# A change to a kernel

A Trainium2 kernel in raw Bass. Each change is traced through the code before it is run; then its result is given, and at the end why.

## The inputs

From the reference program:

~~~python
kernel_name = 'mk_conv_preact_d2_conv_nchw128_4916a9'
~~~

The reference program's inputs, by name, type and shape:

~~~text
x: float32 [8, 128, 256, 256]
L0_conv_w_c1: float32 [128, 512]
L0_conv_b_c1: float32 [128]
L0_conv_bn1_g: float32 [128]
L0_conv_bn1_b: float32 [128]
L0_conv_dw_w: float32 [128, 1, 3, 3]
L0_conv_dw_b: float32 [128]
L0_conv_gn_g: float32 [128]
L0_conv_gn_b: float32 [128]
L0_conv_pw1_w: float32 [128, 128]
L0_conv_pw1_b: float32 [128]
L0_conv_pw2_w: float32 [128, 128]
L0_conv_pw2_b: float32 [128]
L0_conv_w_c2: float32 [512, 128]
L0_conv_b_c2: float32 [512]
L0_conv_bn2_g: float32 [512]
L0_conv_bn2_b: float32 [512]
L1_conv_kernel: float32 [4, 4]
~~~

## The kernel

This version passes the check below. Parts that the changes do not touch are left out, as marked.

~~~python
import numpy as np
import concourse.bass as bass
from concourse import mybir
from contextlib import ExitStack
F32 = mybir.dt.float32
F32R = mybir.dt.float32r
BF16 = mybir.dt.bfloat16
ALU = mybir.AluOpType
ACT = mybir.ActivationFunctionType
AX = mybir.AxisListType
B, C, H, W = 8, 128, 256, 256
HW = H * W
# ... lines 13 to 17 left out
BANK = 512
TAPS = 9
BN_W = 6
V_BC1, V_BN1G, V_BN1B, V_DWB, V_GNG, V_GNB, V_PW1B, V_PW2B = range(8)
V_BC2, V_BN2G, V_BN2B, V_DWW = 8, 12, 16, 20
V_ALL = V_DWW + TAPS
# ... lines 24 to 30 left out
K_QM = K_M48 + 48
# ... lines 32 to 52 left out
class Chain:
    def __init__(self, engine, semaphore, base=0):
        self.engine, self.semaphore, self.base, self.n = engine, semaphore, base, 0
    def link(self, instruction):
        self.n += 1
        instruction.then_inc(self.semaphore, 1)
        self.engine.wait_ge(self.semaphore, self.base + self.n)
def build(nc, x, vec, wc1, pw1, pw2, wc2, kern, halo_k, const, out):
# ... lines 61 to 63 left out
    with ExitStack() as keep:
        def sbk(name, shape, dt=F32):
            return keep.enter_context(nc.sbuf_tensor(name, shape, dt))
        V = sbk("vectors", [128, V_ALL])
# ... lines 68 to 74 left out
        keepers = dict(sem=sem, V=V, KR=KR, neg_half=neg_half,
                       x_gmean=x_gmean, x_cmean=x_cmean, z_sum=z_sum, z_sq=z_sq)
        phase_conv1(nc, keepers, x, vec, wc1, kern, halo_k, const, z_d)
        K = sbk("constants", [128, K_ALL])
        n128 = sbk("mean_over_channels", [128, 128])
        quarter = sbk("quarter", [128, 128])
        gram = sbk("gram", [128, C + 1])
        keepers.update(K=K, n128=n128, quarter=quarter, gram=gram)
# ... lines 83 to 94 left out
STR = 4
AGAIN = CH1 - RES
ZP = 6
# ... lines 98 to 114 left out
STREAM = [item for item in numbered(LOAD_ORDER) if item[0] != "a"]
# ... lines 116 to 118 left out
def phase_conv1(nc, kp, x, vec, wc1, kern, halo_k, const, z_d):
    V = kp["V"]
    CW = ROWS1 * W
    ZW = CW // 4
    with ExitStack() as ctx:
        sb = lambda name, shape, dt=F32: ctx.enter_context(nc.sbuf_tensor(name, shape, dt))
        ps = lambda name, shape: ctx.enter_context(nc.psum_tensor(name, shape, F32))
# ... lines 126 to 141 left out
        bias = sb("z_bias", [128, 1])
        zp = [ps(f"z_psum{i}", [128, ZW]) for i in range(ZP)]
        small = ps("small1", [128, 4])
# ... lines 145 to 165 left out
        def wait_loaded(engine, b, kind, i, last):
            if kind == "a":
                engine.wait_ge(s_home[i], b * 16 + 16)
                return
            if last:
                at = i
                engine.wait_ge(s_flow[at % STR], (FILLS0 + (B - 1) * FILLS + at // STR + 1) * 16)
            else:
                at = STREAM_AT[(kind, i)]
                batch = b if kind == "r" else b - 1
                engine.wait_ge(s_flow[at % STR], batch * (FILLS * 16) + (FILLS0 + at // STR + 1) * 16)
        @block.sync
        def _(sp):
            for dst, src in ((g4[:], const[:, K_G4:K_G4 + C]), (V[:], vec), (w_sub, wc1), (kp["KR"][:], kern)):
                sp.dma_start(dst, src).then_inc(s_const, 16)
            def fetch(b, kind, i, slot):
                dst, done = (home[:, i, :], s_home[i]) if kind == "a" else (flow[:, slot, :], s_flow[slot])
# ... lines 183 to 194 left out
            def body(b, first):
                nxt = b + 1
                now = nxt - 1
                for kind, i in numbered(LOAD_ORDER):
                    into, less = (now, 0) if kind == "r" else (nxt, 1)
# ... lines 200 to 204 left out
                    if at >= STR:
                        before = STREAM[at - STR]
                        wait_taken(into, less - (before[0] == "s"), *before)
                    elif first:
                        wait_taken(into, less, *flowing[at - STR])
                    else:
                        before = STREAM[at - STR]
                        wait_taken(into, less + (before[0] != "s"), *before)
# ... lines 213 to 216 left out
            for i in range(AGAIN):
                if i >= STR:
                    wait_taken(B - 1, 0, "r", i - STR)
                else:
                    before = STREAM[i - STR]
                    wait_taken(B - 1, before[0] != "s", *before)
# ... lines 223 to 231 left out
        def _(dve):
            dve.wait_ge(s_const, 16 * 4)
            pair = w_sub.rearrange("p (a b) o -> p a b o", b=2)
            nc.vector.tensor_tensor(t_ab[:, 0:2, :], pair[:, :, 0, :], pair[:, :, 1, :], ALU.add).then_inc(s_prep, 1)
# ... lines 236 to 239 left out
            nc.vector.tensor_tensor(wp[:, :, 0, :], tp[:, :, 0, :], tp[:, :, 1, :], ALU.add).then_inc(s_prep, 1)
# ... lines 241 to 244 left out
            def count(b, q, prologue):
# ... lines 246 to 252 left out
                for k in range(CW // BANK):
                    piece = (home if kind == "a" else flow)[:, at, k * BANK:(k + 1) * BANK]
                    ins = nc.vector.bn_stats(stats[:, q * (CW // BANK) + k, :], piece)
                ins.then_inc(s_stat, 1)
            def fold(b):
# ... lines 258 to 266 left out
                ch.link(nc.vector.scalar_tensor_tensor(d[:], d[:], d[:], mv[:, 1:2], ALU.mult, ALU.add))
# ... lines 268 to 270 left out
                nc.vector.tensor_scalar(ve[:], small[:, 1:2], EPS, None, ALU.add).then_inc(s_ve, 1)
# ... lines 272 to 275 left out
                nc.vector.tensor_scalar(bias[:], small[:, 2:3], -1.0, None, ALU.mult).then_inc(s_bias, 1)
                assert ch.n == LINKS1
            for q in range(CH1):
                count(0, q, True)
            with dve.Fori(0, B - 1) as b:
                fold(b)
                for q in range(CH1):
                    count(b + 1, q, False)
            fold(B - 1)
        @block.tensor
        def _(pe):
            pe.wait_ge(s_const, 16 * 4)
            def body(b, last):
# ... lines 289 to 293 left out
                for p in range(4):
                    ins = nc.tensor.matmul(small[:, 2:3], w_f[:, p, :], negb[:], start=(p == 0), stop=(p == 3))
                ins.then_inc(s_bmm, 1)
                for q, (kind, i) in enumerate(CONVS):
# ... lines 298 to 302 left out
                    for half in range(ZW // BANK):
                        rows = slice(half * 4, half * 4 + 4)
                        for p in range(4):
                            ins = nc.tensor.matmul(zp[q % ZP][:, half * BANK:(half + 1) * BANK],
                                                   w_f[:, p, :], px[:, p // 2, p % 2, rows, :],
                                                   start=(p == 0), stop=(p == 3))
                    ins.then_inc(s_conv, 1)
# ... lines 310 to 313 left out
        def _(act):
# ... lines 315 to 317 left out
            with act.Fori(0, B) as b:
                act.wait_ge(s_bias, b + 1)
                for q, (kind, i) in enumerate(CONVS):
                    act.wait_ge(s_conv, b * CH1 + q + 1)
                    act.wait_ge(s_zst[q % ZT], b * 16 * (CH1 // ZT) + 16 * (q // ZT + 1))
                    nc.scalar.activation(zt[:, q % ZT, :], zp[q % ZP][:], ACT.Identity, bias=bias[:],
                                         accum_out=kp["z_sum"][:, bass.ds(b * CH1 + q, 1)]).then_inc(s_evac, 1)
                    act.wait_ge(s_evac, b * CH1 + q + 1)
                    nc.scalar.activation(zp[q % ZP][:], zp[q % ZP][:], ACT.Square, bias=bias[:],
                                         accum_out=kp["z_sq"][:, bass.ds(b * CH1 + q, 1)]).then_inc(s_sq, 1)
                    chunk = chunk_of(kind, i)
                    act.dma_start(zv[bass.ds(b, 1), :, chunk * ZW:(chunk + 1) * ZW].rearrange("b c n -> c (b n)"),
                                  zt[:, q % ZT, :]).then_inc(s_zst[q % ZT], 16)
            for i in range(ZT):
                act.wait_ge(s_zst[i], 16 + 16 * B * CH1 // ZT)
R2 = 8
UNIT2 = R2 * W2
HALF = BANK
STEPS = H2 // R2
ALL2 = B * STEPS
# ... lines 338 to 344 stand in the diff
LAG_TAPS = 2
LAG_STATS = 3
# ... lines 347 to 357 stand in the diff
for unit in range(ALL2):
    DVE_BEFORE.append(DVE_BEFORE[-1] + split_of(unit)[1])
    ACT_BEFORE.append(ACT_BEFORE[-1] + split_of(unit)[2])
    ADD_BEFORE.append(ADD_BEFORE[-1] + split_of(unit)[2] - 1)
PRODUCTS = [(e, n) for e in range(ALL2) for n in range(split_of(e)[2])]
def phase_mix(nc, kp, pw1, pw2, const, z_d, u_d):
    K, V, n128, neg_half = kp["K"], kp["V"], kp["n128"], kp["neg_half"]
    gram = kp["gram"]
    with ExitStack() as ctx:
        sb = lambda name, shape, dt=F32: ctx.enter_context(nc.sbuf_tensor(name, shape, dt))
        ps = lambda name, shape: ctx.enter_context(nc.psum_tensor(name, shape, F32))
        sem = kp["sem"]
        ring = sb("h_ring", [128, R2 * RING + 2, W2 + 2])
        o_buf = sb("depthwise_out", [128, O_SLOTS, UNIT2])
        z_in = sb("z_in", [128, LOADED, UNIT2])
        h_in = sb("h_in", [128, LOADED, UNIT2])
        diag = sb("tap_diagonals", [128, PE_MOST, C])
# ... lines 375 to 381 stand in the diff
        bst = sb("o_stats", [128, HALVES, BN_W])
        mv = sb("o_mean_var", [128, 2])
        waiter = sb("waiter2", [128, 1])
        t = sb("small_columns", [128, 10])
# ... lines 386 to 394 stand in the diff
        s_id = sem("identity_loaded")
        s_zero = sem("ring_edges_zeroed")
        s_fill = sem("gap_rows_zeroed")
        s_lk = sem("vector_link2")
        s_lk_tap = sem("tap_link")
        s_lk_ln = sem("layer_norm_link")
        s_pow = sem("pow_wanted2")
        s_rs = sem("rstd_ready2")
        s_bn1 = sem("bn1_ready")
        s_z = [sem(f"z_loaded{i}") for i in range(LOADED)]
        s_h = sem("h_rows_ready")
        s_hst = [sem(f"h_stored{i}") for i in range(8)]
        s_hin = [sem(f"h_loaded{i}") for i in range(LOADED)]
        s_dw = sem("dw_psum_ready")
        s_pr = sem("tap_products_ready")
        s_add = sem("tap_products_added")
        s_oo = sem("depthwise_complete")
        s_o = sem("o_stats_done")
        s_lnm = sem("ln_columns_ready")
        s_lna = sem("ln_average_ready")
        s_ln = sem("pw1_folded_ready")
        s_lnb = sem("pw1_bias_product")
        s_b1 = sem("pw1_bias_ready")
        s_p1 = sem("pw1_ready")
        s_g1 = sem("gelu1_ready")
        s_p2 = sem("pw2_ready")
        s_u = sem("u_ready")
        s_tr = sem("u_transposed_psum")
        s_ut = sem("u_transposed_sbuf")
        s_gm = sem("gram_half_done")
        s_gacc = sem("gram_added")
        s_ust = [sem(f"u_stored{i}") for i in range(LOADED)]
        zv = z_d.rearrange("c b n -> b c n")
        uv = u_d.rearrange("c b n -> b c n")
        block = ctx.enter_context(nc.Block())
        def place_of(e):
            return e // STEPS * (STEPS + 1) + e % STEPS
        def last_reader(at):
# ... lines 433 to 438 stand in the diff
            b, j = divmod(at - RING, STEPS + 1)
            if j < STEPS:
                e = b * STEPS + j
                engine.wait_ge(s_hst[e % 8], 16 * (e // 8 + 1))
        def tap(k, e, first=0, rows=R2):
            kh, kw = k // 3, k % 3
            r = place_of(e) % RING * R2 + kh + first
            return ring[:, r:r + rows, kw:kw + W2]
        def rows_of(e):
            r = 1 + place_of(e) % RING * R2
            return ring[:, r:r + R2, 1:1 + W2]
        def wait_rows(engine, e):
            if e % STEPS == STEPS - 1:
                engine.wait_ge(s_h, e + 1)
# ... lines 453 to 460 stand in the diff
        def _(sp):
            sp.dma_start(K[:, 0:C], const[:, 0:C]).then_inc(s_id, 16)
            def part(d, e):
                b, j = divmod(e, STEPS)
                return d[b, :, j * UNIT2:(j + 1) * UNIT2]
            def load_z(e):
                if e >= LOADED:
                    sp.wait_ge(s_h, e - LOADED + 1)
                sp.dma_start(z_in[:, e % LOADED, :], part(zv, e)).then_inc(s_z[e % LOADED], 16)
            def store_h(e):
                sp.wait_ge(s_h, e + 1)
# ... lines 472 to 482 stand in the diff
            sp.dma_start(w1[:], pw1).then_inc(s_w, 16)
            sp.dma_start(w2[:], pw2).then_inc(s_w, 16)
            sp.dma_start(K[:, C:], const[:, C:]).then_inc(s_w, 16)
            for p in range(ALL2 + LEAVE + 1):
                l = p - LEAVE
                if p + 2 < ALL2:
                    load_z(p + 2)
                if 0 <= p - 1 < ALL2:
                    store_h(p - 1)
                if 0 <= l + 2 < ALL2:
                    load_h(l + 2)
                if 0 <= l - 1:
                    store_u(l - 1)
            sp.wait_ge(s_w, 48)
            for i in range(LOADED):
                sp.wait_ge(s_ust[i], 16 * len(range(i, ALL2, LOADED)))
        @block.gpsimd
        def _(pool):
            pool.memset(ring[:, 0:1, :], 0.0).then_inc(s_zero, 1)
            pool.memset(ring[:, 1:R2 * RING + 2, 0:W2 + 2:W2 + 1], 0.0).then_inc(s_zero, 1)
            pool.memset(u_tr[:, :, :, C:C + 1], 1.0).then_inc(s_zero, 1)
            pool.memset(n128[:], 1.0 / C).then_inc(s_zero, 1)
            pool.memset(kp["quarter"][:], 1.0 / GRP).then_inc(s_zero, 1)
            def gap(b):
                at = b * (STEPS + 1) + STEPS
                wait_place(pool, at)
                r = 1 + at % RING * R2
                if at % RING == 0:
                    pool.memset(ring[:, R2 * RING + 1, :], 0.0)
                if at % RING == RING - 1:
                    pool.memset(ring[:, 0, :], 0.0)
                pool.memset(ring[:, r:r + R2:R2 - 1, :], 0.0).then_inc(s_fill, 1)
            def power(n):
                pool.wait_ge(s_pow, n)
                nc.gpsimd.tensor_tensor(t[:, 3:4], t[:, 2:3], neg_half[:, 0:1], ALU.pow).then_inc(s_rs, 1)
            def sum_products(e, n):
                first = products[:, ACT_BEFORE[e] % PR_SLOTS, :]
                pool.wait_ge(s_pr, ACT_BEFORE[e] + n + 1)
                if n > 1:
                    pool.wait_ge(s_add, ADD_BEFORE[e] + n - 1)
                nc.gpsimd.tensor_tensor(first, first, products[:, (ACT_BEFORE[e] + n) % PR_SLOTS, :],
                                        ALU.add).then_inc(s_add, 1)
            power(1)
            for e in range(ALL2):
# ... lines 527 to 536 stand in the diff
                nc.gpsimd.tensor_tensor(o, o, products[:, ACT_BEFORE[e] % PR_SLOTS, :], ALU.add).then_inc(s_oo, 1)
            power(B + 1)
        @block.vector
        def _(dve):
            N = float(B * HW2)
            lk = Chain(dve, s_lk)
            lk.link(nc.vector.memset(gram[:], 0.0))
            lk.link(nc.vector.reduce_sum(t[:, 0:1], kp["z_sum"][:], AX.X))
            lk.link(nc.vector.reduce_sum(t[:, 1:2], kp["z_sq"][:], AX.X))
            lk.link(nc.vector.tensor_scalar(t[:, 0:2], t[:, 0:2], 1.0 / N, None, ALU.mult))
            lk.link(nc.vector.tensor_tensor(t[:, 4:5], t[:, 0:1], t[:, 0:1], ALU.mult))
            lk.link(nc.vector.tensor_tensor(t[:, 4:5], t[:, 1:2], t[:, 4:5], ALU.subtract))
            nc.vector.tensor_scalar(t[:, 2:3], t[:, 4:5], EPS, None, ALU.add).then_inc(s_pow, 1)
            lk.link(nc.vector.tensor_tensor(t[:, 5:6], t[:, 0:1], V[:, V_BC1:V_BC1 + 1], ALU.add))
            lk.link(nc.vector.tensor_tensor(t[:, 6:7], V[:, V_BC1:V_BC1 + 1], t[:, 5:6], ALU.subtract))
            dve.wait_ge(s_rs, 1)
            lk.link(nc.vector.tensor_tensor(bn1_a[:], t[:, 3:4], V[:, V_BN1G:V_BN1G + 1], ALU.mult))
            nc.vector.scalar_tensor_tensor(bn1_d[:], t[:, 6:7], bn1_a[:], V[:, V_BN1B:V_BN1B + 1],
                                           ALU.mult, ALU.add).then_inc(s_bn1, 1)
            dve.wait_ge(s_id, 16)
            for k in range(PE_MOST):
# ... lines 558 to 588 stand in the diff
                nc.vector.memset(waiter[:], 0.0)
                ln.link(nc.vector.bn_aggr(mv[:], bst[:].rearrange("p a b -> p (a b)")))
                ln.link(nc.vector.tensor_tensor(t[:, 0:1], mv[:, 0:1], V[:, V_DWB:V_DWB + 1], ALU.add))
                nc.vector.scalar_tensor_tensor(t[:, 1:2], t[:, 0:1], t[:, 0:1], mv[:, 1:2],
# ... lines 593 to 600 stand in the diff
            def norm_fold(b):
                if b == 0:
                    dve.wait_ge(s_w, 48)
                dve.wait_ge(s_rs, b + 2)
                ln.link(nc.vector.tensor_tensor(t[:, 6:7], t[:, 3:4], V[:, V_GNG:V_GNG + 1], ALU.mult))
                ln.link(nc.vector.tensor_scalar(w1f[:, b % 2, :], w1[:], t[:, 6:7], None, ALU.mult))
                nc.vector.scalar_tensor_tensor(t[:, 7:8], t[:, 8:9], t[:, 6:7], V[:, V_GNB:V_GNB + 1],
                                               ALU.mult, ALU.add).then_inc(s_ln, 1)
            def norm_bias(b):
                dve.wait_ge(s_lnb, b + 1)
                nc.vector.tensor_tensor(b1[:, b % 2:b % 2 + 1], tr_p[:, 0:1], V[:, V_PW1B:V_PW1B + 1],
                                        ALU.add).then_inc(s_b1, 1)
            def add_gram(b):
                dve.wait_ge(s_gm, (b + 1) * HALVES)
# ... lines 615 to 692 stand in the diff
                    pe.wait_ge(s_gacc, m // HALVES)
                for q in range(4):
                    ins = nc.tensor.matmul(g_p[:, 0:C + 1], u_tr[:, m % 2, q, 0:C], u_tr[:, m % 2, q, :],
# ... lines 696 to 728 stand in the diff
            act.wait_ge(s_zero, 2)
            def gelu_first(e):
                act.wait_ge(s_z[e % LOADED], 16 * (e // LOADED + 1))
                at = place_of(e)
                wait_place(act, at)
                rows = by_rows(z_in[:, e % LOADED, :])
                if at % RING == RING - 1:
                    nc.scalar.activation(ring[:, 0, 1:1 + W2], rows[:, R2 - 1, :], ACT.Gelu,
                                         scale=bn1_a[:], bias=bn1_d[:])
                if at % RING == 0 and at > 0:
# ... lines 739 to 754 stand in the diff
                nc.scalar.activation(u_tr[:, m % 2, :, 0:C], tr_p[:].rearrange("p (q c) -> p q c", c=C),
                                     ACT.Copy).then_inc(s_ut, 1)
            def tap_product(e, n):
                if n == 0:
                    wait_rows(act, e)
                i = ACT_BEFORE[e] + n
                if i >= PR_SLOTS:
                    e0, n0 = PRODUCTS[i - PR_SLOTS]
                    if n0 == 0:
                        act.wait_ge(s_oo, e0 + 1)
                    else:
                        act.wait_ge(s_add, ADD_BEFORE[e0] + n0)
                k = TAPS - split_of(e)[2] + n
# ... lines 768 to 789 stand in the diff
XW = ROWS3 * W
XS = 4
US = 4
YS = 8
KS = 4
AHEAD3 = 2
LAG_SPLIT = 3
LAG_BLUR = 4
LAG_LOAD = AHEAD3 + 1
LAG_STORE = AHEAD3 + LAG_BLUR + 1
LAG_SEAM = LAG_STORE + 2
PADW = W + 4
QUAD = 4
NQ = NG // QUAD
LINKS_GN = 7
FIRST, SECOND, MIDDLE, DRAIN, END = range(5)
def group_at(b, phase, k, lag):
# ... lines 807 to 809 left out
def phase_tail(nc, kp, wc2, x, u_d, y_d, out):
    K, V, neg_half, gram, quarter = kp["K"], kp["V"], kp["neg_half"], kp["gram"], kp["quarter"]
# ... lines 812 to 814 left out
    with ExitStack() as ctx:
        sb = lambda name, shape, dt=F32: ctx.enter_context(nc.sbuf_tensor(name, shape, dt))
        ps = lambda name, shape: ctx.enter_context(nc.psum_tensor(name, shape, F32))
# ... lines 818 to 826 left out
        u_t = sb("u_in", [128, US, UW])
# ... lines 828 to 854 left out
        cv = [ps(f"conv2_psum{s}", [128, BANK]) for s in range(4)]
        bl = [ps(f"blur_psum{t}", [128, GRP, W]) for t in range(2)]
        small = cv[2]
        s_w = sem("conv2_weights_loaded")
# ... lines 859 to 866 left out
        s_u = [sem(f"u_in_loaded{i}") for i in range(US)]
# ... lines 868 to 902 left out
        def phases(engine, body):
            body(0, FIRST)
            body(1, SECOND)
            with engine.Fori(2, B) as b:
# ... lines 907 to 910 left out
        def _(sp):
            sp.dma_start(w[:], wc2).then_inc(s_w, 16)
            def load_unit(b, k):
                sp.wait_ge(s_sq, b * UNITS + k + 1)
                sp.dma_start(u_t[:, k % US, :],
                             uv[bass.ds(b, 1), :, k * UW:(k + 1) * UW].rearrange("b c n -> c (b n)")
                             ).then_inc(s_u[k % US], 16)
# ... lines 918 to 921 left out
            def load_group(b, k):
# ... lines 923 to 928 left out
                slot = g % YS
                sp.wait_ge(s_st[slot], b * (32 * NG // YS) - 32 * NG // YS + 32 * (g // YS) + 32)
                for t in range(2):
                    sp.dma_start(y_t[:, slot, t], yr[bass.ds(n * GRP, GRP), t * 128:(t + 1) * 128, :].rearrange(
                        "c p w -> p c w")).then_inc(s_in[slot], 16)
# ... lines 934 to 970 left out
        def _(pool):
            for y in (y_hi, y_lo):
                for cols in (slice(0, 2), slice(2 + W, PADW)):
                    pool.memset(y[:, :, :, cols].bitcast(F32), 0.0).then_inc(s_set, 1)
            for y in (seam_hi, seam_lo):
                for cols in (slice(0, 2), slice(2 + W, PADW)):
# ... lines 977 to 979 left out
            def rests(b, phase, k):
# ... lines 981 to 987 left out
                for t in range(2):
                    part = slice(t * GRP, (t + 1) * GRP)
# ... lines 990 to 1005 left out
        def _(dve):
# ... lines 1007 to 1022 left out
            b2 = V[:, V_BC2:V_BC2 + 4]
            lk.link(nc.vector.tensor_tensor(t4[:, 0, :], cv[3][:, 0:4], b2, ALU.add))
            nc.vector.tensor_scalar(t4[:, 1, :], cv[3][:, 4:8], EPS, None, ALU.add).then_inc(s_v, 1)
            lk.link(nc.vector.tensor_tensor(t4[:, 3, :], b2, t4[:, 0, :], ALU.subtract))
            for kw in range(4):
                for kh in range(4):
                    for to, first, cols in ((band, K_TM, 128), (sband, K_SM, 48)):
# ... lines 1030 to 1034 left out
                        else:
                            lk.link(nc.vector.scalar_tensor_tensor(to[:, kw, :], mask, scalar, to[:, kw, :],
                                                                   ALU.mult, ALU.add))
# ... lines 1038 to 1041 left out
            nc.vector.tensor_scalar(d_t[:, 4 * C:8 * C], band_lo[:].bitcast(F32).rearrange("p k m -> p (k m)"), 0.0, None,
                                    ALU.not_equal, ALU.add, accum_out=rest_n[:]).then_inc(s_v, 1)
            dve.wait_ge(s_rs, 1)
            lk.link(nc.vector.tensor_tensor(bn2_a[:], t4[:, 2, :], V[:, V_BN2G:V_BN2G + 4], ALU.mult))
            lk.link(nc.vector.tensor_tensor(t4[:, 4, :], t4[:, 3, :], bn2_a[:], ALU.mult))
            nc.vector.tensor_tensor(bn2_d[:], t4[:, 4, :], V[:, V_BN2B:V_BN2B + 4], ALU.add).then_inc(s_bn2, 1)
            dve.wait_ge(s_p, 5)
            nc.vector.tensor_copy(rest_i[:], cv[0][0:1, 0:1]).then_inc(s_ready, 1)
            def pairs(b, k):
                for p in range(2):
                    dve.wait_ge(s_ge, b * (4 * UNITS) + 4 * k + 2 * p + 2 + 4)
                    for m, op in enumerate((ALU.add, ALU.subtract)):
                        ins = nc.vector.tensor_tensor(sums_t[:, 2 * m + p, :], g_t[:, k % 2, p, :], cv[2 * p + 1][:], op)
                    ins.then_inc(s_s1, 1)
            def quads(b, k):
# ... lines 1057 to 1059 left out
                for e, op in enumerate((ALU.add, ALU.subtract)):
                    ins = nc.vector.tensor_tensor(dv[:, :, e], sv[:, :, 0], sv[:, :, 1], op)
                ins.then_inc(s_s2, 1)
            def residual(b, k):
                i = k % XS
                dve.wait_ge(s_x[i], b * (16 * UNITS // XS) + 16 * (k // XS) + 16)
                dve.wait_ge(s_s2, b * UNITS + k + 1)
                nc.vector.scalar_tensor_tensor(x_t[:, i, :], d_t[:], 0.5, x_t[:, i, :],
                                               ALU.mult, ALU.add).then_inc(s_y, 1)
            def take(b, k, t):
# ... lines 1070 to 1072 left out
                nc.vector.scalar_tensor_tensor(y_t[:, g % YS, t], bl[t][:], rs_b[:, bass.ds(n, 1)],
                                               y_t[:, g % YS, t], ALU.mult, ALU.add).then_inc(s_ev, 1)
            def take_seam(b, k):
# ... lines 1076 to 1079 left out
                nc.vector.scalar_tensor_tensor(keep_t[:, q % KS, :], small[0:48, 0:W], rs_s[:, bass.ds(at, 1)],
                                               keep_t[:, q % KS, :], ALU.mult, ALU.add).then_inc(s_sev, 1)
            def body(b, phase):
# ... lines 1083 to 1085 left out
                for k in range(LAG_BLUR if phase == END else UNITS):
                    if phase <= MIDDLE:
                        pairs(b, k)
                    if done and k == 1:
# ... lines 1090 to 1094 left out
                        gl.link(nc.vector.scalar_tensor_tensor(st[:, 2:3], st[:, 0:1], 2.0 / NCH, st[:, 1:2],
                                                               ALU.mult, ALU.add))
# ... lines 1097 to 1099 left out
                    if done and k == 2:
                        dve.wait_ge(s_grs, b)
                        dve.wait_ge(s_gl, b * LINKS_GN)
                        for j, col in enumerate((9, 8)):
                            nc.vector.tensor_scalar(spread[:, j, :], K[:, K_GM:K_GM + NG], st[:, col:col + 1],
                                                    None, ALU.mult)
                            ins = nc.vector.tensor_scalar(spread_s[:, j, :], K[:, K_QM:K_QM + NQ], st[:, col:col + 1],
                                                          None, ALU.mult)
                        ins.then_inc(s_gsp, 1)
                    if phase <= MIDDLE:
                        quads(b, k)
                        residual(b, k)
                    if done and k == 1:
# ... lines 1113 to 1115 left out
                        nc.vector.scalar_tensor_tensor(st[:, 7:8], small[:, 1:2], EPS, st[:, 6:7],
                                                       ALU.add, ALU.subtract).then_inc(s_gve, 1)
# ... lines 1118 to 1135 left out
        def _(pe):
            pe.wait_ge(s_w, 16)
# ... lines 1138 to 1144 left out
            for s in range(4):
                nc.tensor.matmul(cv[3][:, s:s + 1], w[:, s * C:(s + 1) * C], mean_u[:], start=True, stop=True)
                ins = nc.tensor.matmul(cv[3][:, 4 + s:5 + s], prod[:, s * C:(s + 1) * C], ones[:], start=True, stop=True)
            ins.then_inc(s_p, 1)
# ... lines 1149 to 1154 left out
            def convolve(b, phase, k):
                pe.wait_ge(s_u[k % US], b * (16 * UNITS // US) + 16 * (k // US) + 16)
                for s in range(4):
# ... lines 1158 to 1168 left out
                    nc.tensor.matmul(cv[s][:], w[:, s * C:(s + 1) * C], u_t[:, k % US, :],
                                     start=True, stop=True).then_inc(s_mm, 1)
            def blur(b, k, t, products):
# ... lines 1172 to 1177 left out
                for m, (wt, y) in enumerate(products):
                    if m == 1:
                        pe.wait_ge(s_lo, 2 * at + t + 1)
                    for kw in range(4):
                        for c in range(2):
                            ch = t * GRP + 2 * c
                            ins = nc.tensor.matmul(bl[t][:, 2 * c:2 * c + 2, :], wt[:, kw, :],
# ... lines 1185 to 1187 left out
                ins.then_inc(s_t, 1)
            def seam(b, phase, k, products):
# ... lines 1190 to 1199 left out
                for m, (wt, y) in enumerate(products):
                    for kw in range(4):
                        ins = nc.tensor.matmul(small[0:48, 0:W], wt[:, kw, :], y[:, kw:kw + W],
                                               start=(m == 0 and kw == 0),
                                               stop=(m == len(products) - 1 and kw == 3))
                ins.then_inc(s_smm, 1)
# ... lines 1206 to 1247 left out
        def _(act):
# ... lines 1249 to 1258 left out
            def gelus(b, k):
                act.wait_ge(s_s1, b * (2 * UNITS) + 2 * k + 2)
                for s in range(4):
# ... lines 1262 to 1264 left out
                    nc.scalar.activation(to, cv[s][:], ACT.Gelu, scale=bn2_a[:, s:s + 1],
                                         bias=bn2_d[:, s:s + 1], **more).then_inc(s_ge, 1)
            def finish(b, k):
# ... lines 1268 to 1272 left out
                nc.scalar.activation(junk[:], x_t[:, i, :], ACT.Square, bias=neg_gm[:, bass.ds(b, 1)],
                                     accum_out=y_sq[:, bass.ds(b, 1), k]).then_inc(s_sq, 1)
            def split(b, phase, k):
# ... lines 1276 to 1278 left out
                slot = g % YS
                act.wait_ge(s_in[slot], b * (32 * NG // YS) - 32 * NG // YS + 32 * (g // YS) + 32)
# ... lines 1281 to 1286 left out
                src = y_t[:, slot].rearrange("p t c w -> p (t c) w")
                nc.scalar.activation(y_hi[:, h, :, 2:2 + W], src, ACT.Identity,
                                     bias=nm_b[:, bass.ds(n, 1)]).then_inc(s_hi, 1)
                nc.scalar.activation(y_c[:], src, ACT.Identity,
                                     bias=nm_b[:, bass.ds(n, 1)]).then_inc(s_c, 1)
            def split_seam(b, phase, k):
# ... lines 1293 to 1297 left out
                nc.scalar.activation(seam_hi[:, 2:2 + W], seam_t[:, q % 2, :], ACT.Identity,
                                     bias=nm_s[:, bass.ds(at, 1)]).then_inc(s_shi, 1)
                nc.scalar.activation(seam_c[:], seam_t[:, q % 2, :], ACT.Identity,
                                     bias=nm_s[:, bass.ds(at, 1)]).then_inc(s_sc, 1)
# ... lines 1302 to 1355 left out
~~~

## The check

Each version is built for the chip and then run in the instruction-level simulator with its race detector on. The run must end, and the outputs must be finite and agree with the reference within bounds. A version can fail by a data race, a semaphore race, a deadlock, NaN or inf, wrong values, a read of memory that it has not written, or a refusal by the build. The simulator fills memory that was never written with NaN and refuses most reads of bytes that still belong to an earlier tile.

## Change 1, to the kernel above

~~~diff
--- before.py
+++ after.py
@@ -338,7 +338,7 @@
 HALVES = 2 * STEPS
 RING = 6
 O_SLOTS = 19
-PR_SLOTS = 6
+PR_SLOTS = 7
 LOADED = 3
 LEAVE = 21
 ALONE = LEAVE - 2
@@ -347,11 +347,11 @@
 LAG_COLUMNS = LAG_STATS - 1
 LAG_NORM = LAG_COLUMNS + 1
 LAG_BIAS = LAG_NORM + 1
-FIRST_TAPS = (3, 3, 3)
-STEADY_TAPS = (1, 4, 4)
-PE_MOST = max(FIRST_TAPS[0], STEADY_TAPS[0])
+FIRST_TAPS = ((4, 3, 2), (3, 4, 2))
+STEADY_TAPS = ((1, 5, 3), (1, 4, 4), (2, 4, 3), (1, 4, 4))
+PE_MOST = 4
 def split_of(e):
-    return FIRST_TAPS if e < ALONE else STEADY_TAPS
+    return FIRST_TAPS[e % 2] if e < ALONE else STEADY_TAPS[e % 4]
 DVE_BEFORE = [0]
 ACT_BEFORE = [0]
 ADD_BEFORE = [0]
@@ -375,7 +375,7 @@
         w1 = sb("pw1_weights", [128, C])
         w1f = sb("pw1_folded", [128, 2, C])
         w2 = sb("pw2_weights", [128, C])
-        v_t = sb("gelu1_out", [128, 2, UNIT2])
+        v_t = sb("gelu1_out", [128, 2, HALF])
         products = sb("tap_products", [128, PR_SLOTS, UNIT2])
         u_t = sb("u_tile", [128, LOADED, UNIT2])
         u_tr = sb("u_transposed", [128, 2, 4, C + 1])
@@ -386,9 +386,9 @@
         bn1_a = sb("bn1_scale", [128, 1])
         bn1_d = sb("bn1_shift", [128, 1])
         b1 = sb("pw1_bias", [128, 2])
-        dw_p = ps("dw_psum", [128, UNIT2])
-        p1_p = ps("pw1_psum", [128, UNIT2])
-        p2_p = ps("pw2_psum", [128, UNIT2])
+        dw_p = [ps(f"dw_psum{i}", [128, UNIT2]) for i in range(2)]
+        p1_p = ps("pw1_psum", [128, HALF])
+        p2_p = ps("pw2_psum", [128, HALF])
         tr_p = ps("transpose_psum", [128, BANK])
         g_p = ps("gram_psum", [128, BANK])
         s_w = sem("pw_weights_loaded")
@@ -433,6 +433,8 @@
             b, j = divmod(at, STEPS + 1)
             return b * STEPS + min(j + 1, STEPS - 1) if j < STEPS else min((b + 1) * STEPS, ALL2 - 1)
         def wait_place(engine, at):
+            if at == RING - 1:
+                engine.wait_ge(s_oo, 1)
             if at < RING:
                 return
             engine.wait_ge(s_oo, last_reader(at - RING) + 1)
@@ -453,8 +455,6 @@
                 engine.wait_ge(s_fill, e // STEPS + 1)
             else:
                 engine.wait_ge(s_h, e + 2)
-        def tap_psum(e):
-            return p2_p if e < ALONE and e % 2 == 1 else dw_p
         def by_rows(flat):
             return flat.rearrange("p (r c) -> p r c", c=W2)
         @block.sync
@@ -472,11 +472,11 @@
                 sp.dma_start(by_rows(part(zv, e)), rows_of(e)).then_inc(s_hst[e % 8], 16)
             def load_h(l):
                 if l >= LOADED:
-                    sp.wait_ge(s_u, l - LOADED + 1)
+                    sp.wait_ge(s_u, 2 * (l - LOADED + 1))
                 sp.wait_ge(s_hst[l % 8], 16 * (l // 8 + 1))
                 sp.dma_start(h_in[:, l % LOADED, :], part(zv, l)).then_inc(s_hin[l % LOADED], 16)
             def store_u(l):
-                sp.wait_ge(s_u, l + 1)
+                sp.wait_ge(s_u, 2 * l + 2)
                 sp.dma_start(part(uv, l), u_t[:, l % LOADED, :]).then_inc(s_ust[l % LOADED], 16)
             load_z(0)
             load_z(1)
@@ -527,10 +527,10 @@
                 b, j = divmod(e, STEPS)
                 if j == STEPS - 4:
                     gap(b)
+                if j == 1 and b >= 1:
+                    power(b + 1)
                 for n in range(1, split_of(e)[2]):
                     sum_products(e, n)
-                    if n == 1 and j == 1 and b >= 1:
-                        power(b + 1)
                 pool.wait_ge(s_add, ADD_BEFORE[e + 1])
                 pool.wait_ge(s_lk_tap, DVE_BEFORE[e + 1])
                 o = o_buf[:, e % O_SLOTS, :]
@@ -558,31 +558,32 @@
                 nc.vector.tensor_scalar(diag[:, k, :], K[:, K_ID:K_ID + C], V[:, V_DWW + k:V_DWW + k + 1],
                                         None, ALU.mult).then_inc(s_bn1, 1)
             taps = Chain(dve, s_lk_tap)
-            def residual(l):
+            def residual(m):
+                l, half = divmod(m, 2)
                 slot = l % LOADED
-                dve.wait_ge(s_p2, l + 1)
+                at = slice(half * HALF, (half + 1) * HALF)
+                dve.wait_ge(s_p2, m + 1)
                 dve.wait_ge(s_hin[slot], 16 * (l // LOADED + 1))
                 if l >= LOADED:
                     dve.wait_ge(s_ust[slot], 16 * (l // LOADED))
                     dve.wait_ge(s_tr, 2 * (l - LOADED) + 2)
-                nc.vector.scalar_tensor_tensor(u_t[:, slot, :], p2_p[:], V[:, V_PW2B:V_PW2B + 1],
-                                               h_in[:, slot, :], ALU.add, ALU.add).then_inc(s_u, 1)
+                nc.vector.scalar_tensor_tensor(u_t[:, slot, at], p2_p[:], V[:, V_PW2B:V_PW2B + 1],
+                                               h_in[:, slot, at], ALU.add, ALU.add).then_inc(s_u, 1)
             def add_tap(e, n):
                 on_pe, on_dve, _ = split_of(e)
                 if n == 0:
                     dve.wait_ge(s_dw, 2 * e + 2)
                 if n == on_dve - 1 and e >= O_SLOTS:
-                    dve.wait_ge(s_p1, e - O_SLOTS + 1)
-                acc = tap_psum(e)[:]
+                    dve.wait_ge(s_p1, 2 * (e - O_SLOTS) + 2)
+                acc = dw_p[e % 2][:]
                 to = o_buf[:, e % O_SLOTS, :] if n == on_dve - 1 else acc
                 k = on_pe + n
                 taps.link(nc.vector.scalar_tensor_tensor(by_rows(to), tap(k, e), V[:, V_DWW + k:V_DWW + k + 1],
                                                          by_rows(acc), ALU.mult, ALU.add))
-            def statistics(e):
+            def statistics(e, half):
                 dve.wait_ge(s_oo, e + 1)
-                for half in range(2):
-                    nc.vector.bn_stats(bst[:, 2 * e % HALVES + half, :],
-                                       o_buf[:, e % O_SLOTS, half * HALF:(half + 1) * HALF]).then_inc(s_o, 1)
+                nc.vector.bn_stats(bst[:, 2 * e % HALVES + half, :],
+                                   o_buf[:, e % O_SLOTS, half * HALF:(half + 1) * HALF]).then_inc(s_o, 1)
             ln = Chain(dve, s_lk_ln)
             def norm_columns(b):
                 dve.wait_ge(s_o, (b + 1) * HALVES)
@@ -593,8 +594,8 @@
                                                ALU.mult, ALU.add).then_inc(s_lnm, 1)
             def norm_variance(b):
                 dve.wait_ge(s_lna, b + 1)
-                ln.link(nc.vector.tensor_copy(t[:, 4:5], p1_p[:, 0:1]))
-                ln.link(nc.vector.scalar_tensor_tensor(t[:, 5:6], t[:, 4:5], t[:, 4:5], p1_p[:, 1:2],
+                ln.link(nc.vector.tensor_copy(t[:, 4:5], tr_p[:, 0:1]))
+                ln.link(nc.vector.scalar_tensor_tensor(t[:, 5:6], t[:, 4:5], t[:, 4:5], tr_p[:, 1:2],
                                                        ALU.mult, ALU.subtract))
                 nc.vector.tensor_scalar(t[:, 2:3], t[:, 5:6], -1.0, EPS, ALU.mult, ALU.add).then_inc(s_pow, 1)
                 ln.link(nc.vector.tensor_tensor(t[:, 8:9], V[:, V_DWB:V_DWB + 1], t[:, 4:5], ALU.subtract))
@@ -615,78 +616,73 @@
                 nc.vector.tensor_tensor(gram[:], gram[:], g_p[:, 0:C + 1], ALU.add).then_inc(s_gacc, 1)
                 dve.wait_ge(s_gacc, b + 1)
             for p in range(LAG_TAPS, ALL2 + LEAVE + 2):
-                l, e = p - LEAVE, p - LAG_TAPS
+                l, e, f = p - LEAVE, p - LAG_TAPS, p - LAG_STATS
                 b, j = divmod(p, STEPS)
-                tapping = e < ALL2
-                if j == LAG_BIAS and 1 <= b <= B:
-                    norm_bias(b - 1)
-                if 0 <= l < ALL2:
-                    residual(l)
+                on_dve = split_of(e)[1] if e < ALL2 else 0
+                normal = 1 <= b <= B
+                leaving = 0 <= l < ALL2
+                if leaving:
+                    residual(2 * l)
+                if j == LAG_BIAS and normal:
+                    norm_fold(b - 1)
+                for n in range(min(on_dve, 2)):
+                    add_tap(e, n)
+                if 0 <= f < ALL2:
+                    statistics(f, 0)
+                if leaving:
+                    residual(2 * l + 1)
                 if l >= STEPS and (l - 1) % STEPS == 0:
                     add_gram((l - 1) // STEPS - 1)
-                if j == LAG_NORM and 1 <= b <= B:
+                if j == LAG_NORM and normal:
                     norm_variance(b - 1)
-                if tapping:
-                    add_tap(e, 0)
-                if 0 <= p - LAG_STATS < ALL2:
-                    statistics(p - LAG_STATS)
-                if j == LAG_COLUMNS and 1 <= b <= B:
+                if j == LAG_BIAS and normal:
+                    norm_bias(b - 1)
+                for n in range(2, on_dve):
+                    add_tap(e, n)
+                if 0 <= f < ALL2:
+                    statistics(f, 1)
+                if j == LAG_COLUMNS and normal:
                     norm_columns(b - 1)
-                if j == LAG_NORM and 1 <= b <= B:
-                    norm_fold(b - 1)
-                if tapping:
-                    for n in range(1, split_of(e)[1]):
-                        add_tap(e, n)
         @block.tensor
         def _(pe):
             pe.wait_ge(s_bn1, 1 + PE_MOST)
             pe.wait_ge(s_zero, 5)
-            def taps_step(e):
-                wait_rows(pe, e)
-                before = e - 2 if e < ALONE else e - 1
-                if before >= 0:
-                    pe.wait_ge(s_lk_tap, DVE_BEFORE[before + 1])
+            def taps_half(e, half):
+                if half == 0:
+                    wait_rows(pe, e)
+                    if e >= 2:
+                        pe.wait_ge(s_lk_tap, DVE_BEFORE[e - 1])
                 count = split_of(e)[0]
-                for half in range(2):
-                    for k in range(count):
-                        ins = nc.tensor.matmul(tap_psum(e)[:, half * HALF:(half + 1) * HALF], diag[:, k, :],
-                                               tap(k, e, half * R2 // 2, R2 // 2),
-                                               start=(k == 0), stop=(k == count - 1))
-                    ins.then_inc(s_dw, 1)
-            def pw2_step(l):
-                pe.wait_ge(s_g1, l + 1)
-                if l >= 1:
-                    pe.wait_ge(s_u, l)
-                else:
-                    pe.wait_ge(s_lk_tap, DVE_BEFORE[ALONE])
-                for half in range(2):
-                    at = slice(half * HALF, (half + 1) * HALF)
-                    ins = nc.tensor.matmul(p2_p[:, at], w2[:], v_t[:, l % 2, at], start=True, stop=True)
-                ins.then_inc(s_p2, 1)
-            def pw1_step(l):
-                if l >= 1:
-                    pe.wait_ge(s_g1, l)
-                if l % STEPS == 0:
-                    pe.wait_ge(s_ln, l // STEPS + 1)
-                for half in range(2):
-                    at = slice(half * HALF, (half + 1) * HALF)
-                    ins = nc.tensor.matmul(p1_p[:, at], w1f[:, l // STEPS % 2, :], o_buf[:, l % O_SLOTS, at],
-                                           start=True, stop=True)
-                ins.then_inc(s_p1, 1)
-            def transpose_half(l, half):
-                m = 2 * l + half
-                pe.wait_ge(s_u, l + 1)
+                for k in range(count):
+                    ins = nc.tensor.matmul(dw_p[e % 2][:, half * HALF:(half + 1) * HALF], diag[:, k, :],
+                                           tap(k, e, half * R2 // 2, R2 // 2),
+                                           start=(k == 0), stop=(k == count - 1))
+                ins.then_inc(s_dw, 1)
+            def pw2_half(m):
+                pe.wait_ge(s_g1, m + 1)
+                if m >= 1:
+                    pe.wait_ge(s_u, m)
+                nc.tensor.matmul(p2_p[:], w2[:], v_t[:, m % 2, :], start=True, stop=True).then_inc(s_p2, 1)
+            def pw1_half(m):
+                l, half = divmod(m, 2)
+                if m >= 1:
+                    pe.wait_ge(s_g1, m)
+                if m % HALVES == 0:
+                    pe.wait_ge(s_ln, m // HALVES + 1)
+                nc.tensor.matmul(p1_p[:], w1f[:, m // HALVES % 2, :],
+                                 o_buf[:, l % O_SLOTS, half * HALF:(half + 1) * HALF],
+                                 start=True, stop=True).then_inc(s_p1, 1)
+            def transpose_half(m):
+                l, half = divmod(m, 2)
+                pe.wait_ge(s_u, m + 1)
                 if m >= 1:
                     pe.wait_ge(s_ut, m)
-                if half == 0 and (l + 2) % STEPS == 0 and l + 2 < ALL2:
-                    pe.wait_ge(s_b1, (l + 2) // STEPS + 1)
                 for q in range(4):
                     at = half * HALF + q * C
                     ins = nc.tensor.transpose(tr_p[:, q * C:(q + 1) * C], u_t[:, l % LOADED, at:at + C],
                                               K[:, K_ID:K_ID + C])
                 ins.then_inc(s_tr, 1)
-            def gram_half(l, half):
-                m = 2 * l + half
+            def gram_half(m):
                 j = m % HALVES
                 pe.wait_ge(s_ut, m + 1)
                 if j == 0 and m > 0:
@@ -696,33 +692,37 @@
                                            start=(j == 0 and q == 0), stop=(j == HALVES - 1 and q == 3))
                 ins.then_inc(s_gm, 1)
             for p in range(LAG_TAPS, ALL2 + LEAVE + 2):
-                l = p - LEAVE
+                e = p - LAG_TAPS
                 b, j = divmod(p, STEPS)
-                if 0 <= l < ALL2:
-                    pw2_step(l)
-                if j == LAG_BIAS and 1 <= b <= B:
-                    if b == 1:
-                        pe.wait_ge(s_w, 48)
-                    pe.wait_ge(s_ln, b)
-                    if l >= 1:
-                        pe.wait_ge(s_ut, 2 * l - 2)
-                    nc.tensor.matmul(tr_p[:, 0:1], w1[:], t[:, 7:8], start=True, stop=True).then_inc(s_lnb, 1)
-                if 0 <= l + 1 < ALL2:
-                    pw1_step(l + 1)
-                if 0 <= l - 1 < ALL2:
-                    transpose_half(l - 1, 0)
-                if 0 <= l - 2:
-                    gram_half(l - 2, 1)
-                if j == LAG_NORM and 1 <= b <= B:
-                    pe.wait_ge(s_lnm, b)
-                    if l + 2 >= 1:
-                        pe.wait_ge(s_g1, l + 2)
-                    nc.tensor.matmul(p1_p[:, 0:2], n128[:], t[:, 0:2], start=True, stop=True).then_inc(s_lna, 1)
-                if p - LAG_TAPS < ALL2:
-                    taps_step(p - LAG_TAPS)
-                if 0 <= l - 1 < ALL2:
-                    transpose_half(l - 1, 1)
-                    gram_half(l - 1, 0)
+                for half in range(2):
+                    m = 2 * (p - LEAVE) + half
+                    now = half == 1 and 1 <= b <= B
+                    if 0 <= m < 2 * ALL2:
+                        pw2_half(m)
+                    if j == LAG_BIAS and now:
+                        if b == 1:
+                            pe.wait_ge(s_w, 48)
+                        pe.wait_ge(s_ln, b)
+                        if m >= 2:
+                            pe.wait_ge(s_ut, m - 1)
+                        nc.tensor.matmul(tr_p[:, 0:1], w1[:], t[:, 7:8], start=True, stop=True).then_inc(s_lnb, 1)
+                    if 0 <= m + 1 < 2 * ALL2:
+                        pw1_half(m + 1)
+                    if j == LAG_NORM and now:
+                        pe.wait_ge(s_lnm, b)
+                        if m >= 2:
+                            pe.wait_ge(s_ut, m - 1)
+                        nc.tensor.matmul(tr_p[:, 0:2], n128[:], t[:, 0:2], start=True, stop=True).then_inc(s_lna, 1)
+                    if e < ALL2:
+                        taps_half(e, half)
+                    if 0 <= m - 1 < 2 * ALL2:
+                        if j == LAG_NORM and now:
+                            pe.wait_ge(s_pow, b + 1)
+                        if j == LAG_BIAS and now:
+                            pe.wait_ge(s_b1, b)
+                        transpose_half(m - 1)
+                    if 0 <= m - 3 < 2 * ALL2:
+                        gram_half(m - 3)
         @block.scalar
         def _(act):
             act.wait_ge(s_bn1, 1)
@@ -739,16 +739,15 @@
                     nc.scalar.activation(ring[:, R2 * RING + 1, 1:1 + W2], rows[:, 0, :], ACT.Gelu,
                                          scale=bn1_a[:], bias=bn1_d[:])
                 nc.scalar.activation(rows_of(e), rows, ACT.Gelu, scale=bn1_a[:], bias=bn1_d[:]).then_inc(s_h, 1)
-            def gelu_second(l):
-                b = l // STEPS
-                act.wait_ge(s_p1, l + 1)
-                if l >= 2:
-                    act.wait_ge(s_p2, l - 1)
-                if l % STEPS == 0:
+            def gelu_second(m):
+                b = m // HALVES
+                act.wait_ge(s_p1, m + 1)
+                if m >= 2:
+                    act.wait_ge(s_p2, m - 1)
+                if m % HALVES == 0:
                     act.wait_ge(s_b1, b + 1)
-                nc.scalar.activation(v_t[:, l % 2, :], p1_p[:], ACT.Gelu, bias=b1[:, b % 2:b % 2 + 1]).then_inc(s_g1, 1)
-            def evacuate(l, half):
-                m = 2 * l + half
+                nc.scalar.activation(v_t[:, m % 2, :], p1_p[:], ACT.Gelu, bias=b1[:, b % 2:b % 2 + 1]).then_inc(s_g1, 1)
+            def evacuate(m):
                 act.wait_ge(s_tr, m + 1)
                 if m >= 2:
                     act.wait_ge(s_gm, m - 1)
@@ -768,22 +767,22 @@
                 nc.scalar.activation(by_rows(products[:, i % PR_SLOTS, :]), tap(k, e), ACT.Copy,
                                      scale=V[:, V_DWW + k:V_DWW + k + 1]).then_inc(s_pr, 1)
             for p in range(ALL2 + LEAVE + 2):
-                l, e = p - LEAVE, p - LAG_TAPS
-                tapping = 0 <= e < ALL2
+                m, e = 2 * (p - LEAVE), p - LAG_TAPS
+                products_now = split_of(e)[2] if 0 <= e < ALL2 else 0
+                if 0 <= m < 2 * ALL2:
+                    gelu_second(m)
                 if p < ALL2:
                     gelu_first(p)
-                if tapping:
-                    for n in range(2):
-                        tap_product(e, n)
-                if 0 <= l + 1 < ALL2:
-                    gelu_second(l + 1)
-                if 0 <= l - 1 < ALL2:
-                    evacuate(l - 1, 0)
-                if tapping:
-                    for n in range(2, split_of(e)[2]):
-                        tap_product(e, n)
-                if 0 <= l - 1 < ALL2:
-                    evacuate(l - 1, 1)
+                if 0 <= m - 2 < 2 * ALL2:
+                    evacuate(m - 2)
+                if products_now:
+                    tap_product(e, 0)
+                if 0 <= m + 1 < 2 * ALL2:
+                    gelu_second(m + 1)
+                if 0 <= m - 1 < 2 * ALL2:
+                    evacuate(m - 1)
+                for n in range(1, products_now):
+                    tap_product(e, n)
 ROWS3 = 8
 UNITS = H // ROWS3
 UW = ROWS3 * W // 4
~~~

### Trace

1. Hunks in order:
   - `PR_SLOTS` 6→7.
   - Tap splits become tables, and `PE_MOST` 3→4.
   - `v_t` is halved to [128, 2, HALF].
   - `dw_p` becomes two tiles, while `p1_p` and `p2_p` shrink to HALF.
   - `wait_place` gains a wait at place 5; `tap_psum` goes.
   - SP waits use `2 * ...` on `s_u`.
   - Pool `power` moves to the head of its step.
   - DVE works in half-unit residuals and statistics, and its order changes. `norm_variance` reads `tr_p` instead of `p1_p`, and `norm_fold` moves to `LAG_BIAS`.
   - The PE loop runs by halves. Act `gelu_second` and `evacuate` take m.

2. Constants: STEPS=16, ALL2=128, HALVES=32, UNIT2=1024, HALF=512. PSUM in 2 KiB banks: `dw_p` 2×2, `p1_p` 1, `p2_p` 1, `tr_p` 1, `g_p` 1, which is eight of eight. The Trainium skill's PSUM page gives eight banks of 512 fp32, so each matmul output stays in one bank. SBUF per partition: products +4096, `v_t` −4096, `diag` +512, net 512 bytes. The total cannot be formed because `K_ALL` is left out.

3. Splits: (4,3,2), (3,4,2), (1,5,3), (1,4,4), (2,4,3) each sum to 9. PE uses at most 4 diagonals. DVE builds `PE_MOST` of them with one `s_bn1` each, and PE waits for 1+4=5. Every `on_dve` is at least 3, so `range(min(on_dve, 2))` and `range(2, on_dve)` cover all taps and the last one goes to `o_buf`.

4. Does a products slot get overwritten early with 7 slots? In steady state, adjacent steps hold 3+4 products, so product n=0 of e replaces n=0 of e-2 and waits for `s_oo` ≥ e-1. At the change, e=19 has i=38, replacing 31 = (15,1), and waits for `s_add` ≥ ADD_BEFORE[15]+1. i=39 replaces (16,0) and waits `s_oo` 17. i=41 replaces (17,0) and waits 18. The generic `PRODUCTS[i - PR_SLOTS]` lookup closes each, and none needs a step not yet issued.

5. The ring at place 5: act writes row 0 there, which e=0 reads with kh=0. The new `engine.wait_ge(s_oo, 1)` follows that reader, and step e=0 runs at p=2, so p=5 is no cycle. Place 11 waits on last_reader(5)+1=7, covering e=6, the next reader of row 0.

6. Does `dw_p[e % 2]` get rewritten while DVE uses it? `pe.wait_ge(s_lk_tap, DVE_BEFORE[e - 1])` covers every tap through e-2, and two tiles alternate. `add_tap` waits `s_dw` ≥ 2e+2, both halves. No same-bank overlap remains.

7. Half pipeline. `pw1_half(m)` waits `s_g1` ≥ m, after the gelu of m-1 has read `p1_p`. `gelu_second(m)` waits `s_p2` ≥ m-1, after pw2 of m-2 has read its `v_t` slot. `pw2_half(m)` waits `s_u` ≥ m, after residual m-1 has read `p2_p`. For m=0 there is no earlier user of `p2_p` now that `tap_psum` is gone. `load_h(l)` waits 2(l-2), i.e. residuals through l-3; `store_u(l)` waits 2l+2. For `u_t`, `s_tr` ≥ 2(l-3)+2 and `s_ust` cover reuse. `o_buf` slot reuse at e=19 waits `s_p1` ≥ 2, both halves of l=0.

8. `tr_p` shared by transposes and norm matmuls. At p=35 (b=2, j=3), half 1 has m=29. Issued transposes end at 27, and the wait `s_ut` ≥ 28 says all are evacuated before the matmul. `transpose_half(28)` then waits `s_pow` ≥ 3, which norm_variance(1) raises after both its linked reads of `tr_p`. At p=36, m=31, the bias matmul waits `s_ut` ≥ 30, and `transpose_half(30)` waits `s_b1` ≥ 2. At b=1, p=19 has m=-3, so no transpose runs and those waits are skipped. The bias matmul at p=20 waits `s_ln` ≥ 1, which follows norm_variance(0). Is transpose 0 at p=21 ordered after norm_bias(0)? PE earlier waited `s_g1` ≥ 1 for pw2_half(0), and gelu_second(0) waited `s_b1` ≥ 1. Ordered.

9. Deadlock at an ordinary p, l=p-21. Act does gelu(2l), whose pw1 was issued at p-1 half 1. PE half 0 does pw2(2l), pw1(2l+1), taps half 0, transpose(2l-1), gram(2l-3). DVE does residual(2l), then `add_tap`, which needs taps half 1. Before that, PE half 1 needs `s_u` ≥ 2l+1 (residual 2l, already done) and `s_g1` ≥ 2l+2. Gelu(2l+1) follows evacuate(2l-2), whose transpose was at p-1, and tap_product(e,0), which needs pool step e-2 only. No loop.

10. Deadlock at p=16b+3 and 16b+4. The norm matmul needs `s_lnm` from the end of DVE p=16b+2 and evacuate(2l-1), whose transpose is in half 0. Both precede DVE's own need for `s_dw`. DVE then takes statistics(16b, 0), needing pool step 16b complete, and norm_variance raises `s_pow`. Pool now blocks in `power(b + 1)` at e=16b+1, before its sums; could DVE need that step first? Its last demand before norm_variance is `s_oo` 16b+1, already given by step 16b. At 16b+4, norm_fold waits `s_rs` ≥ b+1 before the taps, and the pool gives it without more DVE work. The bias matmul waits on norm_fold, ahead of taps half 1. norm_bias comes after `add_tap` 0 and 1 and residual(2l+1), whose PE producers precede the blocked transpose.

11. Gram: at l=17, gram(31) is in half 0, and gram(32) in half 1 waits `s_gacc` 1. DVE `add_gram(0)` follows residual(35) and taps, whose PE parts precede gram(32). Even m only has j==0, so half 0 never stalls there. Evacuate(2l-1) needs `s_gm` 2l-2, given by gram(2l-3), after transpose(2l-1).

12. Ends: p=149 has m=256 and 257, giving transpose 255 and grams 253 and 254; p=150 gives gram 255. Act at p=149 evacuates 254 and 255. DVE `add_gram(7)` runs at l=129, p=150. Norms stop at b=8, p=132, and the pool's last `power(9)` follows its loop. Start: pw1_half(0) is at p=20 half 1 after `s_ln` 1.

13. Statistics: both halves of 16b-1 run at p=16b+2 before norm_columns waits for 32b increments. Image b's first write into `bst` follows at 16b+3, after the linked `bn_aggr`. `w1f[:, b % 2]` and `b1` are rewritten two images later, long after their readers. For example, norm_fold(2) at p=52 follows residual(62).

14. Forecast: no fault found. The riskiest new access is `tr_p` as scratch for the norm average, closed by `s_ut` ≥ m-1 before it and `s_pow` ≥ b+1 after it. The residual doubt is the 512 bytes of SBUF beside left-out constants, plus a long web of waits. The version is expected to pass.

Verdict before the run: it passes the check (chance of passing: 86 in 100).

### Result

The version passed the check. It also gave the right result on a Trainium2 chip.

## Why change 1 passed

A near version failed with a data race:

~~~text
RaceCondition: Single-core race (core 0)
WRITE(h_ring) without proper synchronization with prior op READ(h_ring) which is PE instruction #1073, but this WRITE is only synchronized with PE instructions through #1072.
Prior Instruction I-7816 :  PE Matmult wait:S[h_rows_ready]>=2 out=[dt.float32@dw_psum0_set:[[1024, 128], [1, 512]]] in=[dt.float32@h_ring_set:[[6500, 128], [130, 4], [1, 128]], dt.float32@tap_diagonals_set:[[512, 128], [1, 128]]] start_tensor_calc=True stop_tensor_calc=False tile_size=(128, 128) tile_position=(0, 0) 
[cut]
~~~

From that version to this one:

~~~diff
--- before.py
+++ after.py
@@ -434,4 +434,6 @@
             return b * STEPS + min(j + 1, STEPS - 1) if j < STEPS else min((b + 1) * STEPS, ALL2 - 1)
         def wait_place(engine, at):
+            if at == RING - 1:
+                engine.wait_ge(s_oo, 1)
             if at < RING:
                 return
~~~

The easiest place to break is ring row 0. At place 5 (`at % RING == RING - 1`) `gelu_first(5)` writes `ring[:, 0, 1:1 + W2]`, the row that unit 0 reads with kh=0, taps k=0 to 2, all on PE. The `if at < RING: return` exit gives places below 6 no other wait.

The kernel before the change ordered this by accident. With six product slots and three products per early step, `tap_product(2, 0)` had i=6 and waited `s_oo` ≥ 1 at p=4, before `gelu_first(5)`. With seven slots and two products per step, the first such wait is i=7, unit 3's second product, issued at p=5 after `gelu_first(5)`.

The new `engine.wait_ge(s_oo, 1)` restores the order: Pool raises `s_oo` after DVE's taps of unit 0, which waited `s_dw` ≥ 2, both PE halves.

The near version differs only by that wait and its `if`. Its message names the read: a PE matmul waiting `h_rows_ready` ≥ 2, starting its sum into `dw_psum0`, which is unit 0, tap 0. The writing instruction is cut; it is likely act's row-0 write. The rule, that a write needs an ordering after an earlier engine's read, comes from the message; the Trainium skill agrees that engines synchronise only through semaphores.

The trace in hindsight. The forecast was right. Step 5 decided it: it found the row-0 write at place 5, its reader unit 0 and the new wait on `s_oo`, and showed no cycle. It did not trace that the drop from three products per early step to two had removed the earlier accidental wait: with seven slots and three products, i=7 would still be unit 2's, issued at p=4. Step 14 ranked the `tr_p` scratch use as riskiest; steps 8 and 10 close that correctly, but the near run points to the ring. The result settles the SBUF doubt of steps 2 and 14, which rested on the left-out `K_ALL`: the build accepted the net 512 bytes more. It also settles the doubt about the web of waits for the runs made.

To carry over. When a change alters a ring's slot count or the number of items per step, check which other buffers relied on the old reuse wait, and at which trip the new reuse wait first occurs on that engine.
